# A change to a kernel

A Trainium2 kernel in raw Bass. Each change is traced through the code before it is run; then its result is given, and at the end why.

## The inputs

The reference program's inputs, by name, type and shape:

~~~text
L0_attn_hidden_states: float32 [1, 1024, 512]
L0_attn_in_proj_w: float32 [18560, 512]
L0_attn_conv_w: float32 [10240, 1, 4]
L0_attn_conv_b: float32 [10240]
L0_attn_dt_bias: float32 [128]
L0_attn_A_log: float32 [128]
L0_attn_D: float32 [128]
L0_attn_norm_weight: float32 [8192]
L0_attn_out_proj_w: float32 [512, 8192]
L0_ffn_W_base: float32 [512, 512]
L0_ffn_b_base: float32 [512]
L0_ffn_W_router: float32 [8, 512]
L0_ffn_A_stack: float32 [8, 16, 512]
L0_ffn_B_stack: float32 [8, 512, 16]
~~~

## The kernel

This version passes the check below. Parts that the changes do not touch are left out, as marked.

~~~python
from contextlib import ExitStack
import concourse.bass as bass
from concourse import mybir
ALU = mybir.AluOpType
ACT = mybir.ActivationFunctionType
AX = mybir.AxisListType.X
F32 = mybir.dt.float32
F32R = mybir.dt.float32r
BF16 = mybir.dt.bfloat16
P = 128
T = 1024
D = 512
KD = D // P
H = 128
HP = 64
G = 8
CH = 128
NC = T // CH
HALF = 512
CPH = HALF // CH
NT = H // 2
NE, RANK = 8, 16
SCALING = 32.0 / RANK
EPS = 1e-5
STEP_FLOOR = -120.0
GRID_MAGIC = 1.5 * 2.0 ** 14
MASKED = -30000.0
NPART = 3
ROWS = NPART * (1 + CPH)
def program(nc, x, w_tiles, w_bc, w_dt, prm, prm_bc, dt_bias, a_log, norm_w, w2, w_base, w_ra, w_lora_b, b_base, out):
    pos_parts = nc.dram_tensor("pos_parts", (H, 2 * NPART, T), BF16, kind="Internal").ap()
    neg_parts = nc.dram_tensor("neg_parts", (H, 2, 2 * NPART, HALF), BF16, kind="Internal").ap()
    decay_chunk = nc.dram_tensor("decay_chunk", (H, NC), F32, kind="Internal").ap()
    gated = nc.dram_tensor("gated", (NT, P, T), F32, kind="Internal").ap()
    ffn_gate = nc.dram_tensor("ffn_gate", (NC, P, D), F32, kind="Internal").ap()
    with ExitStack() as ctx:
        bank = [ctx.enter_context(nc.psum_tensor(f"bank{i}", [P, 512], F32)) for i in range(8)]
        def keep(name, shape, dt):
            return ctx.enter_context(nc.sbuf_tensor(name, shape, dt))
# ... lines 40 to 43 left out
        ident = keep("ident", [P, P], F32)
# ... lines 45 to 50 left out
def setup_block(nc, bank, xt_hi, xt_lo, dt_tok, decay_tok, ident, x, w_dt, dt_bias, a_log, w_base, w_ra,
                w_lora_b, b_base, pos_parts, neg_parts, decay_chunk, ffn_gate):
    RA = NE + NE * RANK
    with ExitStack() as ctx:
        def sb(name, shape, dt):
            return ctx.enter_context(nc.sbuf_tensor(name, shape, dt))
        def sem(name):
            return ctx.enter_context(nc.semaphore(name))
# ... lines 59 to 90 left out
        base = sb("base", [P, NC, D], F32)
# ... lines 92 to 95 left out
        first = sb("first", [P, NC, NE], F32)
# ... lines 97 to 130 left out
        V_Z = 2 * NC + 1 + 1 + 2
        V_W = V_Z + 1
        V_TAIL = V_W + 6 + 5 + 2 + 10 + 3 + 3
        V_LOGIT = V_TAIL + 2
        with nc.Block() as block:
# ... lines 136 to 158 left out
            def _(pool):
                pool.memset(ident[:], 0.0).then_inc(ident_made, 1)
                pool.wait_ge(ident_made, 1)
                pool.affine_select(out=ident[:], in_=ident[:], compare_op=ALU.not_equal, fill=1.0, base=0,
                                   pattern=[[-1, P]], channel_multiplier=1).then_inc(ident_made, 1)
                for buf, n in ((reset, CH), (reset8, NE)):
                    pool.memset(buf[:], 1.0).then_inc(resets_made, 1)
                pool.wait_ge(resets_made, 2)
                for buf in (reset, reset8):
                    pool.memset(buf[:, :, 0:1], 0.0).then_inc(resets_made, 1)
                for n, (s, hi, lo) in enumerate(((wdt_s, wdt_hi, wdt_lo), (wra_s, wra_hi, wra_lo), (wb_s, wb_hi, wb_lo))):
                    pool.wait_ge(wsplit_hi, n + 1)
                    pool.tensor_tensor(lo[:], s[:], hi[:].bitcast(F32), ALU.subtract).then_inc(wsplit_lo, 1)
# ... lines 172 to 316 left out
            def _(pe):
# ... lines 318 to 365 left out
                for t in range(NC):
                    if t >= 4:
                        pe.wait_ge(lora_added, t - 3)
                    pe.matmul(bank[t % 4][:], hmix_t[:, t * P:(t + 1) * P], lora_b[:], start=True, stop=True).then_inc(lora_psum, 1)
def for_each_tile(eng, start_group, tile):
    def group(j, last):
        start_group(j, last)
        with eng.Fori(0, G // 2 - 1) as g2:
            for par in range(2):
                tile(j, g2 * 2 + par, par, j * 8 + g2 * 2 + par, True, True, False)
        for par in range(2):
            g = G - 2 + par
            tile(j, g, par, j * 8 + g, not (last and par), not last, bool(par) and not last)
    with eng.Fori(0, G - 1) as j:
        group(j, False)
    group(G - 1, True)
def scan_block(nc, bank, xt_hi, xt_lo, dt_tok, decay_tok, ident, sumsq, w_tiles, w_bc, prm, prm_bc,
               pos_parts, neg_parts, decay_chunk, gated):
    with ExitStack() as ctx:
        def sb(name, shape, dt):
            return ctx.enter_context(nc.sbuf_tensor(name, shape, dt))
        def sem(name):
            return ctx.enter_context(nc.semaphore(name))
        proj, turn, expo, yoff, ydiag = bank[0:2], bank[2:4], bank[4:6], bank[6], bank[7]
# ... lines 390 to 392 left out
        g_t = sb("g_t", [P, T], F32)
        b_t = sb("b_t", [P, T], F32)
        w_s = sb("w_s", [P, KD, 2, P], F32)
        w_hi = [sb(f"w_hi{i}", [P, KD, 2, P], F32R) for i in range(2)]
        w_lo = [sb(f"w_lo{i}", [P, KD, 2, P], F32R) for i in range(2)]
        wbc_s = sb("wbc_s", [P, KD, 2, P], F32)
        wbc_hi = sb("wbc_hi", [P, KD, 2, P], F32R)
        wbc_lo = sb("wbc_lo", [P, KD, 2, P], F32R)
        prm_s = [sb(f"prm_s{i}", [P, 8], F32) for i in range(2)]
        prmbc_s = sb("prmbc_s", [P, 2, 8], F32)
        PAD = 3
        pre = [sb(f"pre{i}", [P, PAD + T], F32) for i in range(2)]
        conv = sb("conv", [P, T], F32)
        hs_t = [sb(f"hs_t{i}", [P, T], F32) for i in range(2)]
        sgate = [sb(f"sgate{i}", [P, T], F32) for i in range(2)]
        x_dt = sb("x_dt", [P, NC, 2, HP], F32)
        x_dec = sb("x_dec", [P, NC, 2, HP], F32)
        decay = [[sb(f"decay{h}{u}", [P, HALF], F32) for u in range(2)] for h in range(2)]
        state = sb("state", [P, NC, P], F32)
        from_start = sb("from_start", [P, T], F32)
        y = sb("y", [P, T], F32)
        sq = sb("sq", [P, T], F32)
        exp_r = [sb(f"exp_r{i}", [P, 2, T], BF16) for i in range(2)]
        exp_l = [sb(f"exp_l{i}", [P, 4, P], BF16) for i in range(2)]
        own_r = [sb(f"own_r{i}", [P, T], BF16) for i in range(2)]
        dec_s = [sb(f"dec_s{i}", [P, 2, NC], F32) for i in range(2)]
        sel = sb("sel", [P, 2, HP], BF16)
        ident_b = sb("ident_b", [P, P], BF16)
        causal = sb("causal", [P, CPH, CH], BF16)
        w_in = sem("w_in")
        wbc_in = sem("wbc_in")
        prm_in = sem("prm_in")
        rows_in = sem("rows_in")
        gated_out = sem("gated_out")
        consts = sem("scan_consts")
# ... lines 428 to 434 left out
        conv_step = sem("conv_step")
        silu_done = sem("silu_done")
        gate_done = sem("gate_done")
        bc_turned = sem("bc_turned")
        bc_copied = sem("bc_copied")
        c_moved = sem("c_moved")
        turned = sem("turned")
        x_done = sem("x_done")
        xdec_done = sem("xdec_done")
        expo_done = sem("expo_done")
        exp_done = sem("exp_done")
        mix_done = sem("mix_done")
        state_psum = sem("state_psum")
        state_step = sem("state_step")
        ydiag_done = sem("ydiag_done")
        yoff_done = sem("yoff_done")
        y_step = sem("y_step")
        sq_done = sem("sq_done")
        sumsq_done = sem("sumsq_done")
        HS = slice(0, HALF), slice(HALF, T)
        STATE_STEPS = 1 + 2 * (NC - 2)
        def conv_base(j, g):
            return j * 80 + g * 8 + 24
        def proj_base(j, g):
            return j * 36 + g * 4 + 8
        START = 1
        rings = (y_step, yoff_done, state_psum, sumsq_done, ydiag_done, xdec_done, exp_done, gated_out, state_step)
        with nc.Block() as block:
            @block.sync
            def _(sp):
# ... lines 465 to 475 left out
                sp.dma_start(w_s[:], w_tiles[0]).then_inc(w_in, 16)
                sp.dma_start(prm_s[0][:], prm[0]).then_inc(prm_in, 16)
                sp.dma_start(wbc_s[:], w_bc[0]).then_inc(wbc_in, 16)
                sp.dma_start(prmbc_s[:], prm_bc[0]).then_inc(wbc_in, 16)
                sp.wait_ge(consts, 16)
                load_rows(0, 0)
                sp.wait_ge(w_lo_done, 1)
                sp.dma_start(w_s[:], w_tiles[1]).then_inc(w_in, 16)
                def start_group(j, last):
                    if not last:
                        sp.wait_ge(wbc_lo_done, j + 1)
                        sp.wait_ge(conv_step, j * 80 + 24)
                        sp.dma_start(wbc_s[:], w_bc[j + 1]).then_inc(wbc_in, 16)
                        sp.dma_start(prmbc_s[:], prm_bc[j + 1]).then_inc(wbc_in, 16)
                def tile(j, g, par, q, has_next, has_second, makes_group):
                    if has_second:
                        sp.wait_ge(w_lo_done, q + 2)
                        sp.dma_start(w_s[:], w_tiles[q + 2]).then_inc(w_in, 16)
                    if has_next:
                        sp.wait_ge(y_step, START + q * 8)
                        sp.wait_ge(rows_in, q * 96 + 96)
                        sp.dma_start(prm_s[1 - par][:], prm[q + 1]).then_inc(prm_in, 16)
                        load_rows(q + 1, 1 - par)
                    sp.wait_ge(y_step, START + q * 8 + 8)
                    sp.dma_start(gated[q], y[:]).then_inc(gated_out, 16)
                for_each_tile(sp, start_group, tile)
                sp.wait_ge(gated_out, START + NT * 16)
            @block.gpsimd
            def _(pool):
                for ring in rings:
                    pool.sem_inc(ring, START)
                for i in range(2):
                    pool.memset(exp_r[i][:], 0.0).then_inc(consts, 1)
                    pool.memset(exp_l[i][:], 1.0).then_inc(consts, 1)
                    pool.memset(own_r[i][:], 0.0).then_inc(consts, 1)
                pool.memset(sel[:], 1.0).then_inc(consts, 1)
                pool.memset(causal[:], 0.0).then_inc(consts, 1)
                pool.wait_ge(consts, 8)
                for i in range(2):
                    v4 = exp_r[i][:].rearrange("r h (u c t) -> r (h u) c t", u=2, c=CPH)
                    n = 0
                    for part in range(2):
                        for a in range(NPART):
# ... lines 519 to 523 left out
                            n += 1
                            ins.then_inc(exp_const if n < 6 else consts, 1)
                pool.affine_select(out=sel[:, 0, :], in_=sel[:, 0, :], compare_op=ALU.is_ge, fill=0.0,
                                   base=2 * NPART - 1, pattern=[[0, HP]], channel_multiplier=-1).then_inc(consts, 1)
                pool.affine_select(out=sel[:, 1, :], in_=sel[:, 1, :], compare_op=ALU.is_ge, fill=0.0,
                                   base=-2 * NPART, pattern=[[0, HP]], channel_multiplier=1).then_inc(consts, 1)
                pool.affine_select(out=causal[:], in_=causal[:], compare_op=ALU.is_ge, fill=MASKED, base=0,
                                   pattern=[[0, CPH], [1, CH]], channel_multiplier=-1).then_inc(consts, 1)
                pool.tensor_copy(ident_b[:], ident[:]).then_inc(consts, 1)
                pool.memset(pre[0][:, 0:PAD], 0.0).then_inc(consts, 1)
                pool.memset(pre[1][:, 0:PAD], 0.0).then_inc(consts, 1)
                pool.memset(y[:], 0.0).then_inc(consts, 1)
                pool.memset(sumsq[:], 0.0).then_inc(consts, 1)
                def split_low(n, buf):
                    pool.wait_ge(w_hi_done, n)
                    pool.tensor_tensor(w_lo[buf][:], w_s[:], w_hi[buf][:].bitcast(F32), ALU.subtract).then_inc(w_lo_done, 1)
                def split_low_bc(n):
                    pool.wait_ge(wbc_hi_done, n)
                    pool.tensor_tensor(wbc_lo[:], wbc_s[:], wbc_hi[:].bitcast(F32), ALU.subtract).then_inc(wbc_lo_done, 1)
                def add_squares(n, slot):
                    for u in range(2):
                        pool.wait_ge(sq_done, n + u + 1)
                        dst = sumsq[:, slot, HS[u]]
                        pool.tensor_tensor(dst, dst, sq[:, HS[u]], ALU.add).then_inc(sumsq_done, 1)
                split_low(1, 0)
                split_low_bc(1)
                split_low(2, 1)
                pool.wait_ge(consts, 18)
                def start_group(j, last):
                    pass
                def tile(j, g, par, q, has_next, has_second, makes_group):
                    for u in range(2):
                        pool.wait_ge(x_done, q * 2 + u + 1)
                        pool.wait_ge(state_psum, START + q * 2)
                        pool.tensor_tensor(x_dec[:, CPH * u:CPH * (u + 1)], x_dt[:, CPH * u:CPH * (u + 1)],
                                           decay_tok[:, CPH * u:CPH * (u + 1), bass.ds(q * 2, 2)].unsqueeze(3)
                                           .to_broadcast([P, CPH, 2, HP]), ALU.mult).then_inc(xdec_done, 1)
                    if makes_group:
                        split_low_bc(j + 2)
                    if has_second:
                        pool.wait_ge(proj_done, proj_base(j, g))
                        split_low(q + 3, par)
                    pool.wait_ge(sumsq_done, START + q * 2)
                    add_squares(q * 2, g)
                for_each_tile(pool, start_group, tile)
                pool.wait_ge(sumsq_done, START + NT * 2)
                add_squares(NT * 2, 0)
            @block.scalar
            def _(act):
                def split_high(n, buf):
                    act.wait_ge(w_in, n * 16)
                    act.activation(w_hi[buf][:], w_s[:], ACT.Copy).then_inc(w_hi_done, 1)
                def split_high_bc(n):
                    act.wait_ge(wbc_in, n * 32)
                    act.activation(wbc_hi[:], wbc_s[:], ACT.Copy).then_inc(wbc_hi_done, 1)
                def evacuate(n, u, dst):
                    act.wait_ge(proj_done, n + 1)
                    act.activation(dst[:, PAD + u * HALF:PAD + (u + 1) * HALF], proj[u][:], ACT.Copy).then_inc(proj_free, 1)
                def silu_conv(n, u, dst):
                    act.wait_ge(conv_step, n + 7 + u)
                    act.activation(dst[:, HS[u]], conv[:, HS[u]], ACT.Silu).then_inc(silu_done, 1)
                def silu_gate(n, u, dst):
                    act.wait_ge(proj_done, n + 1)
                    act.activation(dst[:, HS[u]], proj[u][:], ACT.Silu).then_inc(proj_free, 1)
                def squares(q2):
                    for u in range(2):
                        act.wait_ge(sumsq_done, START + q2)
                        act.activation(sq[:, HS[u]], y[:, HS[u]], ACT.Square).then_inc(sq_done, 1)
                def make_bc(j):
                    act.wait_ge(conv_step, j * 80 + 8)
                    for i in range(2):
                        for u in range(2):
                            evacuate(j * 36 + 4 + 2 * i + u, u, pre[i])
                    act.wait_ge(bc_copied, j * 4)
                    act.wait_ge(c_moved, j)
                    for i, dst in enumerate((b_t, c_next)):
                        for u in range(2):
                            silu_conv(j * 80 + 8 + 8 * i, u, dst)
                split_high(1, 0)
                split_high_bc(1)
                act.wait_ge(consts, 18)
                for u in range(2):
                    evacuate(u, u, pre[0])
                for u in range(2):
                    silu_gate(2 + u, u, sgate[0])
                for u in range(2):
                    silu_conv(0, u, hs_t[0])
                split_high(2, 1)
                make_bc(0)
                def start_group(j, last):
                    act.wait_ge(silu_done, j * 20 + 6)
                    act.wait_ge(yoff_done, START + j * 16)
                    act.activation(c_t[:], c_next[:], ACT.Copy).then_inc(c_moved, 1)
                def tile(j, g, par, q, has_next, has_second, makes_group):
                    act.wait_ge(ydiag_done, START + q * 2)
                    for u in range(2):
                        for h in range(2):
                            act.wait_ge(expo_done, q * 6 + 2 * u + h + 1)
                            act.activation(decay[h][u][:], expo[h][:], ACT.Exp).then_inc(exp_done, 1)
                        if has_next:
                            if u == 0:
                                act.wait_ge(conv_step, conv_base(j, g))
                            evacuate(proj_base(j, g) + u, u, pre[0])
                    act.wait_ge(y_step, START + q * 8)
                    for u in range(2):
                        act.wait_ge(expo_done, q * 6 + 5 + u)
                        act.activation(from_start[:, HS[u]], expo[u][:], ACT.Exp).then_inc(exp_done, 1)
                    if makes_group:
                        split_high_bc(j + 2)
                    if has_next:
                        silu_gate(proj_base(j, g) + 2, 0, sgate[1 - par])
                    squares(q * 2)
                    if has_second:
                        act.wait_ge(proj_done, proj_base(j, g))
                        split_high(q + 3, par)
                    if has_next:
                        for u in range(2):
                            silu_conv(conv_base(j, g), u, hs_t[1 - par])
                        silu_gate(proj_base(j, g) + 3, 1, sgate[1 - par])
                    if makes_group:
                        make_bc(j + 1)
                for_each_tile(act, start_group, tile)
                act.wait_ge(y_step, START + NT * 8)
                squares(NT * 2)
            @block.vector
            def _(dve):
                def convolve(n, src, taps, ready, earlier_silu):
                    for s in range(4):
                        for u in range(2):
                            out = conv[:, HS[u]]
                            tap = 3 - s
                            inp = src[:, u * HALF + tap:u * HALF + tap + HALF]
                            if s == 0:
                                dve.wait_ge(proj_free, ready + u)
                                if earlier_silu is not None:
                                    dve.wait_ge(silu_done, earlier_silu + u)
                                ins = dve.tensor_scalar(out, inp, taps[:, 3:4], taps[:, 4:5], ALU.mult, ALU.add)
                            else:
                                dve.wait_ge(conv_step, n + 2 * (s - 1) + u + 1)
                                ins = dve.scalar_tensor_tensor(out=out, in0=inp, scalar=taps[:, tap:tap + 1], in1=out,
                                                               op0=ALU.mult, op1=ALU.add)
                            ins.then_inc(conv_step, 1)
                def scale_by_dt(q, u):
                    dve.wait_ge(turned, q * 2 + u + 1)
                    dve.tensor_tensor(x_dt[:, CPH * u:CPH * (u + 1)],
                                      turn[u][:].rearrange("s (c h p) -> s c h p", c=CPH, h=2),
                                      dt_tok[:, CPH * u:CPH * (u + 1), bass.ds(q * 2, 2)].unsqueeze(3)
                                      .to_broadcast([P, CPH, 2, HP]), ALU.mult).then_inc(x_done, 1)
# ... lines 672 to 685 left out
                def finish(q, par, u):
                    cols = HS[u]
                    b = q * 8 + 4 * u
                    first = CH if u == 0 else 0
                    at = slice(u * HALF + first, (u + 1) * HALF)
                    if u == 0:
                        dve.wait_ge(sq_done, q * 2 + 2)
                        dve.wait_ge(gated_out, START + q * 16)
                    dve.wait_ge(ydiag_done, START + q * 2 + u + 1)
                    dve.scalar_tensor_tensor(out=y[:, cols], in0=hs_t[par][:, cols], scalar=prm_s[par][:, 5:6],
                                             in1=ydiag[:], op0=ALU.mult, op1=ALU.add).then_inc(y_step, 1)
                    dve.wait_ge(yoff_done, START + q * 2 + u + 1)
                    dve.wait_ge(exp_done, START + q * 6 + 5 + u)
                    dve.tensor_tensor(from_start[:, at], from_start[:, at], yoff[:, first:], ALU.mult).then_inc(y_step, 1)
                    dve.wait_ge(y_step, START + b + 2)
                    dve.tensor_tensor(y[:, at], y[:, at], from_start[:, at], ALU.add).then_inc(y_step, 1)
                    dve.wait_ge(y_step, START + b + 3)
                    dve.tensor_tensor(y[:, cols], y[:, cols], sgate[par][:, cols], ALU.mult).then_inc(y_step, 1)
                dve.wait_ge(consts, 18)
                dve.wait_ge(prm_in, 16)
                def convolve_bc(j):
                    dve.wait_ge(wbc_in, j * 32 + 32)
                    for i in range(2):
                        convolve(j * 80 + 8 + 8 * i, pre[i], prmbc_s[:, i, :], j * 36 + 5 + 2 * i, j * 20 + 1 + 2 * i)
                convolve(0, pre[0], prm_s[0], 1, None)
                convolve_bc(0)
                def start_group(j, last):
                    for u in range(2):
                        dve.wait_ge(bc_turned, j * 4 + u + 1)
                        dve.tensor_copy(b_tok[:, CPH * u:CPH * (u + 1), :].rearrange("t c n -> t (c n)"),
                                        turn[u][:]).then_inc(bc_copied, 1)
                    for u in range(2):
                        dve.wait_ge(bc_turned, j * 4 + u + 3)
                        dve.tensor_copy(g_t[:, HS[u]], turn[u][:]).then_inc(bc_copied, 1)
                def tile(j, g, par, q, has_next, has_second, makes_group):
                    dve.wait_ge(bc_copied, j * 4 + 4)
                    dve.wait_ge(xdec_done, START + q * 2)
                    for u in range(2):
                        scale_by_dt(q, u)
                    for u in range(2):
                        for h in range(2):
                            dve.wait_ge(exp_done, START + q * 6 + 2 * u + h + 1)
                            dve.tensor_tensor(decay[h][u][:], decay[h][u][:], g_t[:, HS[u]],
                                              ALU.mult).then_inc(mix_done, 1)
                    if has_next:
                        dve.wait_ge(prm_in, q * 16 + 32)
                        convolve(conv_base(j, g), pre[0], prm_s[1 - par], proj_base(j, g) + 1, j * 20 + g * 2 + 5)
                    dve.wait_ge(rows_in, q * 96 + 96)
                    chain_states(q, par, 0, NC - 1)
                    for u in range(2):
                        finish(q, par, u)
                    if makes_group:
                        convolve_bc(j + 1)
                for_each_tile(dve, start_group, tile)
            @block.tensor
            def _(pe):
                def project(n, side, u, hi, lo):
                    if not (isinstance(n, int) and n < 2):
                        pe.wait_ge(proj_free, n - 1)
                    terms = [(w, xx, k) for w, xx in ((hi, xt_hi), (lo, xt_hi), (hi, xt_lo)) for k in range(KD)]
                    for i, (w, xx, k) in enumerate(terms):
                        mm = pe.matmul(proj[u][:], w[:, k, side, :], xx[:, k, HS[u]], start=(i == 0), stop=(i == len(terms) - 1))
                    mm.then_inc(proj_done, 1)
                def turn_tile(src, u):
                    for i in range(CPH):
                        c = CPH * u + i
                        mm = pe.transpose(turn[u][:, i * P:(i + 1) * P], src[:, c * CH:(c + 1) * CH], ident[:])
                    return mm
                def exponents(q, par, h, u):
                    pe.matmul(expo[h][:], ident_b[:], causal[:].rearrange("s c l -> s (c l)"), start=True, stop=False)
                    pe.matmul(expo[h][:], exp_l[par][:, 2 * h + u, :], exp_r[par][:, h, HS[u]], start=False,
                              stop=True).then_inc(expo_done, 1)
                def new_states(q, u):
                    pe.wait_ge(xdec_done, START + q * 2 + u + 1)
                    for i in range(min(CPH, NC - 1 - CPH * u)):
                        c = CPH * u + i
                        mm = pe.matmul(turn[u][:, i * P:(i + 1) * P], b_tok[:, c, :],
                                       x_dec[:, c].rearrange("t h p -> t (h p)"), start=True, stop=True)
                    mm.then_inc(state_psum, 1)
                def in_chunk(q, u):
                    pe.wait_ge(y_step, START + q * 8 + u)
                    for h in range(2):
                        pe.wait_ge(mix_done, q * 4 + 2 * u + h + 1)
                        for i in range(CPH):
                            c = CPH * u + i
                            mm = pe.matmul(ydiag[h * HP:(h + 1) * HP, i * CH:(i + 1) * CH], x_dt[:, c, h, :],
                                           decay[h][u][:, i * CH:(i + 1) * CH], start=True, stop=True)
                    mm.then_inc(ydiag_done, 1)
                def off_chunk(q, u):
                    if u:
                        pe.wait_ge(y_step, START + q * 8 + 2)
                    for i in range(CPH):
                        c = CPH * u + i
                        if c == 0:
                            continue
                        pe.wait_ge(state_step, START + q * STATE_STEPS + (1 if c == 1 else 2 * c - 1))
                        mm = pe.matmul(yoff[:, i * CH:(i + 1) * CH], state[:, c, :], c_t[:, c * CH:(c + 1) * CH],
                                       start=True, stop=True)
                    mm.then_inc(yoff_done, 1)
                def project_bc(j):
                    pe.wait_ge(wbc_lo_done, j + 1)
                    for n, (side, u) in enumerate(((0, 0), (0, 1), (1, 0), (1, 1))):
                        project(j * 36 + 4 + n, side, u, wbc_hi, wbc_lo)
                pe.wait_ge(w_lo_done, 1)
                for n, (side, u) in enumerate(((0, 0), (0, 1), (1, 0), (1, 1))):
                    project(n, side, u, w_hi[0], w_lo[0])
                project_bc(0)
                pe.wait_ge(consts, 18)
                def start_group(j, last):
                    pe.wait_ge(state_step, START + j * 8 * STATE_STEPS)
                    for u in range(2):
                        pe.wait_ge(silu_done, j * 20 + 3 + u)
                        turn_tile(b_t, u).then_inc(bc_turned, 1)
                    for u in range(2):
                        pe.wait_ge(silu_done, j * 20 + 5 + u)
                        pe.wait_ge(bc_copied, j * 4 + u + 1)
                        for i in range(CPH):
                            c = CPH * u + i
                            cols = slice(c * CH, (c + 1) * CH)
                            mm = pe.matmul(turn[u][:, i * P:(i + 1) * P], b_t[:, cols], c_next[:, cols], start=True, stop=True)
                        mm.then_inc(bc_turned, 1)
                def tile(j, g, par, q, has_next, has_second, makes_group):
                    def project_next(side, u):
                        if has_next:
                            project(proj_base(j, g) + 2 * side + u, side, u, w_hi[1 - par], w_lo[1 - par])
                    for h in range(2):
                        pe.wait_ge(rows_in, q * 96 + 96)
                        pe.wait_ge(exp_done, START + q * 6)
                        exponents(q, par, h, 0)
                    pe.wait_ge(bc_copied, j * 4 + 4)
                    pe.wait_ge(state_step, START + q * STATE_STEPS)
                    for u in range(2):
                        pe.wait_ge(silu_done, j * 20 + g * 2 + 5 + u)
                        turn_tile(hs_t[par], u).then_inc(turned, 1)
                    if has_next:
                        pe.wait_ge(w_lo_done, q + 2)
                    project_next(0, 0)
                    for h in range(2):
                        pe.wait_ge(exp_done, START + q * 6 + 1 + h)
                        exponents(q, par, h, 1)
                    project_next(0, 1)
                    for u in range(2):
                        pe.wait_ge(exp_done, START + q * 6 + 3 + u)
                        pe.matmul(expo[u][:], sel[:].rearrange("r h p -> r (h p)"), own_r[par][:, HS[u]],
                                  start=True, stop=True).then_inc(expo_done, 1)
                    pe.wait_ge(x_done, q * 2 + 2)
                    new_states(q, 0)
                    project_next(1, 0)
                    new_states(q, 1)
                    in_chunk(q, 0)
                    pe.wait_ge(c_moved, j + 1)
                    off_chunk(q, 0)
                    project_next(1, 1)
                    in_chunk(q, 1)
                    off_chunk(q, 1)
                    if makes_group:
                        project_bc(j + 1)
                for_each_tile(pe, start_group, tile)
def output_block(nc, bank, sumsq, norm_w, w2, gated, ffn_gate, x, out):
    with ExitStack() as ctx:
        def sb(name, shape, dt):
            return ctx.enter_context(nc.sbuf_tensor(name, shape, dt))
        def sem(name):
            return ctx.enter_context(nc.semaphore(name))
# ... lines 850 to 901 left out
            def _(pool):
                pool.memset(ones[:], 1.0).then_inc(c0, 1)
                pool.memset(zero_b[:], 0.0).then_inc(c0, 1)
                pool.memset(eps_col[:], EPS).then_inc(c0, 1)
                with pool.Fori(0, NT // 2) as q2:
                    for par in range(2):
                        q = q2 * 2 + par
                        pool.wait_ge(w2hi_done, q + 1)
                        pool.tensor_tensor(w2_lo[par][:], w2_s[par][:], w2_hi[par][:].bitcast(F32),
                                           ALU.subtract).then_inc(w2lo_done, 1)
            @block.scalar
            def _(act):
                act.wait_ge(c0, 3)
                for n in range(2 * G):
                    act.wait_ge(ssq_done, n + 1)
                    act.activation(rms[:, n // 2, (n % 2) * HALF:(n % 2 + 1) * HALF], bank[n % 8][:], ACT.Sqrt,
                                   bias=eps_col[:], scale=1.0 / T).then_inc(root_done, 1)
                def high_parts(q, q2, par):
                    act.wait_ge(w2_in[par], q2 * 16 + 16)
                    act.activation(w2_hi[par][:], w2_s[par][:], ACT.Copy).then_inc(w2hi_done, 1)
                    act.wait_ge(normed, q + 1)
                    act.activation(yn_hi[par][:], yq[par][:], ACT.Copy).then_inc(yhi_done, 1)
                for q in range(2):
                    high_parts(q, 0, q)
                with act.Fori(1, NT // 2) as q2:
                    for par in range(2):
                        q = q2 * 2 + par
                        act.wait_ge(tile_done, q - 1)
                        high_parts(q, q2, par)
# ... lines 931 to 980 left out
def kernel(**inputs):
# ... lines 982 to 989 left out
    def stationary(rows):
        return rows.reshape(-1, P, KD, P).transpose(0, 3, 2, 1)
    def packs(first, second):
        return np.stack([stationary(first), stationary(second)], axis=3)
# ... lines 994 to 1028 left out
    aps = [nc.dram_tensor(f"in_{k}", v.shape, mybir.dt.from_np(v.dtype), kind="ExternalInput").ap() for k, v in arrays.items()]
    out = nc.dram_tensor("out_0", (NC, P, D), F32, kind="ExternalOutput").ap()
# ... lines 1031 to 1034 left out
~~~

## The check

Each version is built for the chip and then run in the instruction-level simulator with its race detector on. The run must end, and the outputs must be finite and agree with the reference within bounds. A version can fail by a data race, a semaphore race, a deadlock, NaN or inf, wrong values, a read of memory that it has not written, or a refusal by the build. The simulator fills memory that was never written with NaN and refuses most reads of bytes that still belong to an earlier tile. The race detector takes semaphore waits and drains, with what follows from them, as order. Queue order serves between TensorE's matmuls and transposes, except in the row-tile case below; on another engine it does not order a compute instruction's write after an earlier compute instruction's read, whatever the distance. It also counts as data races, when nothing orders them, two engines on one PSUM bank and 32-partition quadrant, reads included; two matmuls from different row tiles of one tiling mode into one bank and quadrant; and two Pool instructions in which different Q7 cores both read or both write the same 16 partitions, the cores being counted from each operand's start partition. A wait on an engine's compute instruction covers its earlier compute instructions. Most reads of SBUF or PSUM bytes last written under another tensor's name are refused, padding included.

## Change 1, to the kernel above

~~~diff
--- before.py
+++ after.py
@@ -24,7 +24,6 @@
 EPS = 1e-5
 STEP_FLOOR = -120.0
 GRID_MAGIC = 1.5 * 2.0 ** 14
-MASKED = -30000.0
 NPART = 3
 ROWS = NPART * (1 + CPH)
 def program(nc, x, w_tiles, w_bc, w_dt, prm, prm_bc, dt_bias, a_log, norm_w, w2, w_base, w_ra, w_lora_b, b_base, out):
@@ -372,10 +371,10 @@
         start_group(j, last)
         with eng.Fori(0, G // 2 - 1) as g2:
             for par in range(2):
-                tile(j, g2 * 2 + par, par, j * 8 + g2 * 2 + par, True, True, False)
+                tile(j, g2 * 2 + par, par, j * 8 + g2 * 2 + par, True, True, False, False)
         for par in range(2):
             g = G - 2 + par
-            tile(j, g, par, j * 8 + g, not (last and par), not last, bool(par) and not last)
+            tile(j, g, par, j * 8 + g, not (last and par), not last, not par and not last, bool(par) and not last)
     with eng.Fori(0, G - 1) as j:
         group(j, False)
     group(G - 1, True)
@@ -417,8 +416,7 @@
         own_r = [sb(f"own_r{i}", [P, T], BF16) for i in range(2)]
         dec_s = [sb(f"dec_s{i}", [P, 2, NC], F32) for i in range(2)]
         sel = sb("sel", [P, 2, HP], BF16)
-        ident_b = sb("ident_b", [P, P], BF16)
-        causal = sb("causal", [P, CPH, CH], BF16)
+        causal = sb("causal", [P, CPH, CH], F32)
         w_in = sem("w_in")
         wbc_in = sem("wbc_in")
         prm_in = sem("prm_in")
@@ -442,6 +440,7 @@
         x_done = sem("x_done")
         xdec_done = sem("xdec_done")
         expo_done = sem("expo_done")
+        expo_free = sem("expo_free")
         exp_done = sem("exp_done")
         mix_done = sem("mix_done")
         state_psum = sem("state_psum")
@@ -452,13 +451,16 @@
         sq_done = sem("sq_done")
         sumsq_done = sem("sumsq_done")
         HS = slice(0, HALF), slice(HALF, T)
+        LAST = G - 1
         STATE_STEPS = 1 + 2 * (NC - 2)
+        def proj_base(j, g):
+            return j * 36 + g * 4 + (12 if isinstance(g, int) and g == LAST else 8)
         def conv_base(j, g):
-            return j * 80 + g * 8 + 24
-        def proj_base(j, g):
-            return j * 36 + g * 4 + 8
+            return j * 80 + g * 8 + (40 if isinstance(g, int) and g == LAST else 24)
+        def silu_base(j, g):
+            return j * 20 + g * 2 + (10 if isinstance(g, int) and g == LAST else 6)
         START = 1
-        rings = (y_step, yoff_done, state_psum, sumsq_done, ydiag_done, xdec_done, exp_done, gated_out, state_step)
+        rings = (y_step, yoff_done, state_psum, sumsq_done, ydiag_done, xdec_done, exp_done, expo_free, gated_out, state_step)
         with nc.Block() as block:
             @block.sync
             def _(sp):
@@ -477,17 +479,17 @@
                 sp.dma_start(prm_s[0][:], prm[0]).then_inc(prm_in, 16)
                 sp.dma_start(wbc_s[:], w_bc[0]).then_inc(wbc_in, 16)
                 sp.dma_start(prmbc_s[:], prm_bc[0]).then_inc(wbc_in, 16)
-                sp.wait_ge(consts, 16)
+                sp.wait_ge(consts, 15)
                 load_rows(0, 0)
                 sp.wait_ge(w_lo_done, 1)
                 sp.dma_start(w_s[:], w_tiles[1]).then_inc(w_in, 16)
                 def start_group(j, last):
                     if not last:
                         sp.wait_ge(wbc_lo_done, j + 1)
-                        sp.wait_ge(conv_step, j * 80 + 24)
+                        sp.wait_ge(conv_step, j * 80 + 16)
                         sp.dma_start(wbc_s[:], w_bc[j + 1]).then_inc(wbc_in, 16)
                         sp.dma_start(prmbc_s[:], prm_bc[j + 1]).then_inc(wbc_in, 16)
-                def tile(j, g, par, q, has_next, has_second, makes_group):
+                def tile(j, g, par, q, has_next, has_second, starts_group, ends_group):
                     if has_second:
                         sp.wait_ge(w_lo_done, q + 2)
                         sp.dma_start(w_s[:], w_tiles[q + 2]).then_inc(w_in, 16)
@@ -509,7 +511,7 @@
                     pool.memset(exp_l[i][:], 1.0).then_inc(consts, 1)
                     pool.memset(own_r[i][:], 0.0).then_inc(consts, 1)
                 pool.memset(sel[:], 1.0).then_inc(consts, 1)
-                pool.memset(causal[:], 0.0).then_inc(consts, 1)
+                pool.memset(causal[:], 1.0).then_inc(consts, 1)
                 pool.wait_ge(consts, 8)
                 for i in range(2):
                     v4 = exp_r[i][:].rearrange("r h (u c t) -> r (h u) c t", u=2, c=CPH)
@@ -527,9 +529,8 @@
                                    base=2 * NPART - 1, pattern=[[0, HP]], channel_multiplier=-1).then_inc(consts, 1)
                 pool.affine_select(out=sel[:, 1, :], in_=sel[:, 1, :], compare_op=ALU.is_ge, fill=0.0,
                                    base=-2 * NPART, pattern=[[0, HP]], channel_multiplier=1).then_inc(consts, 1)
-                pool.affine_select(out=causal[:], in_=causal[:], compare_op=ALU.is_ge, fill=MASKED, base=0,
+                pool.affine_select(out=causal[:], in_=causal[:], compare_op=ALU.is_ge, fill=0.0, base=0,
                                    pattern=[[0, CPH], [1, CH]], channel_multiplier=-1).then_inc(consts, 1)
-                pool.tensor_copy(ident_b[:], ident[:]).then_inc(consts, 1)
                 pool.memset(pre[0][:, 0:PAD], 0.0).then_inc(consts, 1)
                 pool.memset(pre[1][:, 0:PAD], 0.0).then_inc(consts, 1)
                 pool.memset(y[:], 0.0).then_inc(consts, 1)
@@ -545,20 +546,20 @@
                         pool.wait_ge(sq_done, n + u + 1)
                         dst = sumsq[:, slot, HS[u]]
                         pool.tensor_tensor(dst, dst, sq[:, HS[u]], ALU.add).then_inc(sumsq_done, 1)
+                split_low_bc(1)
                 split_low(1, 0)
-                split_low_bc(1)
                 split_low(2, 1)
-                pool.wait_ge(consts, 18)
+                pool.wait_ge(consts, 17)
                 def start_group(j, last):
                     pass
-                def tile(j, g, par, q, has_next, has_second, makes_group):
+                def tile(j, g, par, q, has_next, has_second, starts_group, ends_group):
                     for u in range(2):
                         pool.wait_ge(x_done, q * 2 + u + 1)
                         pool.wait_ge(state_psum, START + q * 2)
                         pool.tensor_tensor(x_dec[:, CPH * u:CPH * (u + 1)], x_dt[:, CPH * u:CPH * (u + 1)],
                                            decay_tok[:, CPH * u:CPH * (u + 1), bass.ds(q * 2, 2)].unsqueeze(3)
                                            .to_broadcast([P, CPH, 2, HP]), ALU.mult).then_inc(xdec_done, 1)
-                    if makes_group:
+                    if starts_group:
                         split_low_bc(j + 2)
                     if has_second:
                         pool.wait_ge(proj_done, proj_base(j, g))
@@ -589,37 +590,40 @@
                     for u in range(2):
                         act.wait_ge(sumsq_done, START + q2)
                         act.activation(sq[:, HS[u]], y[:, HS[u]], ACT.Square).then_inc(sq_done, 1)
-                def make_bc(j):
-                    act.wait_ge(conv_step, j * 80 + 8)
+                def evacuate_bc(j):
                     for i in range(2):
                         for u in range(2):
-                            evacuate(j * 36 + 4 + 2 * i + u, u, pre[i])
-                    act.wait_ge(bc_copied, j * 4)
-                    act.wait_ge(c_moved, j)
+                            evacuate(j * 36 + 2 * i + u, u, pre[i])
+                def silu_bc(j):
                     for i, dst in enumerate((b_t, c_next)):
                         for u in range(2):
-                            silu_conv(j * 80 + 8 + 8 * i, u, dst)
+                            silu_conv(j * 80 + 8 * i, u, dst)
+                split_high_bc(1)
                 split_high(1, 0)
-                split_high_bc(1)
-                act.wait_ge(consts, 18)
+                act.wait_ge(consts, 17)
+                evacuate_bc(0)
+                act.wait_ge(conv_step, 8)
                 for u in range(2):
-                    evacuate(u, u, pre[0])
+                    evacuate(4 + u, u, pre[0])
+                silu_bc(0)
                 for u in range(2):
-                    silu_gate(2 + u, u, sgate[0])
+                    silu_gate(6 + u, u, sgate[0])
+                split_high(2, 1)
                 for u in range(2):
-                    silu_conv(0, u, hs_t[0])
-                split_high(2, 1)
-                make_bc(0)
+                    silu_conv(16, u, hs_t[0])
                 def start_group(j, last):
-                    act.wait_ge(silu_done, j * 20 + 6)
+                    act.wait_ge(silu_done, j * 20 + 4)
                     act.wait_ge(yoff_done, START + j * 16)
                     act.activation(c_t[:], c_next[:], ACT.Copy).then_inc(c_moved, 1)
-                def tile(j, g, par, q, has_next, has_second, makes_group):
+                def tile(j, g, par, q, has_next, has_second, starts_group, ends_group):
                     act.wait_ge(ydiag_done, START + q * 2)
                     for u in range(2):
                         for h in range(2):
                             act.wait_ge(expo_done, q * 6 + 2 * u + h + 1)
-                            act.activation(decay[h][u][:], expo[h][:], ACT.Exp).then_inc(exp_done, 1)
+                            act.activation(decay[h][u][:], expo[h][:], ACT.Relu, scale=-1.0).then_inc(expo_free, 1)
+                        for h in range(2):
+                            act.wait_ge(expo_free, START + q * 6 + 2 * u + h + 1)
+                            act.activation(decay[h][u][:], decay[h][u][:], ACT.Exp, scale=-1.0).then_inc(exp_done, 1)
                         if has_next:
                             if u == 0:
                                 act.wait_ge(conv_step, conv_base(j, g))
@@ -627,8 +631,8 @@
                     act.wait_ge(y_step, START + q * 8)
                     for u in range(2):
                         act.wait_ge(expo_done, q * 6 + 5 + u)
-                        act.activation(from_start[:, HS[u]], expo[u][:], ACT.Exp).then_inc(exp_done, 1)
-                    if makes_group:
+                        act.activation(from_start[:, HS[u]], expo[u][:], ACT.Exp).then_inc(expo_free, 1)
+                    if starts_group:
                         split_high_bc(j + 2)
                     if has_next:
                         silu_gate(proj_base(j, g) + 2, 0, sgate[1 - par])
@@ -636,12 +640,14 @@
                     if has_second:
                         act.wait_ge(proj_done, proj_base(j, g))
                         split_high(q + 3, par)
+                    if ends_group:
+                        silu_bc(j + 1)
                     if has_next:
                         for u in range(2):
                             silu_conv(conv_base(j, g), u, hs_t[1 - par])
                         silu_gate(proj_base(j, g) + 3, 1, sgate[1 - par])
-                    if makes_group:
-                        make_bc(j + 1)
+                    if starts_group:
+                        evacuate_bc(j + 1)
                 for_each_tile(act, start_group, tile)
                 act.wait_ge(y_step, START + NT * 8)
                 squares(NT * 2)
@@ -695,47 +701,52 @@
                     dve.scalar_tensor_tensor(out=y[:, cols], in0=hs_t[par][:, cols], scalar=prm_s[par][:, 5:6],
                                              in1=ydiag[:], op0=ALU.mult, op1=ALU.add).then_inc(y_step, 1)
                     dve.wait_ge(yoff_done, START + q * 2 + u + 1)
-                    dve.wait_ge(exp_done, START + q * 6 + 5 + u)
+                    dve.wait_ge(expo_free, START + q * 6 + 5 + u)
                     dve.tensor_tensor(from_start[:, at], from_start[:, at], yoff[:, first:], ALU.mult).then_inc(y_step, 1)
                     dve.wait_ge(y_step, START + b + 2)
                     dve.tensor_tensor(y[:, at], y[:, at], from_start[:, at], ALU.add).then_inc(y_step, 1)
                     dve.wait_ge(y_step, START + b + 3)
                     dve.tensor_tensor(y[:, cols], y[:, cols], sgate[par][:, cols], ALU.mult).then_inc(y_step, 1)
-                dve.wait_ge(consts, 18)
+                dve.wait_ge(consts, 17)
                 dve.wait_ge(prm_in, 16)
-                def convolve_bc(j):
+                def convolve_bc(j, i):
                     dve.wait_ge(wbc_in, j * 32 + 32)
-                    for i in range(2):
-                        convolve(j * 80 + 8 + 8 * i, pre[i], prmbc_s[:, i, :], j * 36 + 5 + 2 * i, j * 20 + 1 + 2 * i)
-                convolve(0, pre[0], prm_s[0], 1, None)
-                convolve_bc(0)
+                    first = isinstance(j, int) and j == 0 and i == 0
+                    convolve(j * 80 + 8 * i, pre[i], prmbc_s[:, i, :], j * 36 + 1 + 2 * i,
+                             None if first else j * 20 - 1 + 2 * i)
+                convolve_bc(0, 0)
+                convolve_bc(0, 1)
+                convolve(16, pre[0], prm_s[0], 5, 3)
                 def start_group(j, last):
                     for u in range(2):
                         dve.wait_ge(bc_turned, j * 4 + u + 1)
                         dve.tensor_copy(b_tok[:, CPH * u:CPH * (u + 1), :].rearrange("t c n -> t (c n)"),
-                                        turn[u][:]).then_inc(bc_copied, 1)
+                                        expo[u][:]).then_inc(bc_copied, 1)
                     for u in range(2):
                         dve.wait_ge(bc_turned, j * 4 + u + 3)
-                        dve.tensor_copy(g_t[:, HS[u]], turn[u][:]).then_inc(bc_copied, 1)
-                def tile(j, g, par, q, has_next, has_second, makes_group):
+                        dve.tensor_tensor(g_t[:, HS[u]], turn[u][:], causal[:].rearrange("s c l -> s (c l)"),
+                                          ALU.mult).then_inc(bc_copied, 1)
+                def tile(j, g, par, q, has_next, has_second, starts_group, ends_group):
                     dve.wait_ge(bc_copied, j * 4 + 4)
                     dve.wait_ge(xdec_done, START + q * 2)
                     for u in range(2):
                         scale_by_dt(q, u)
                     for u in range(2):
                         for h in range(2):
-                            dve.wait_ge(exp_done, START + q * 6 + 2 * u + h + 1)
+                            dve.wait_ge(exp_done, START + q * 4 + 2 * u + h + 1)
                             dve.tensor_tensor(decay[h][u][:], decay[h][u][:], g_t[:, HS[u]],
                                               ALU.mult).then_inc(mix_done, 1)
+                    if ends_group:
+                        convolve_bc(j + 1, 1)
                     if has_next:
                         dve.wait_ge(prm_in, q * 16 + 32)
-                        convolve(conv_base(j, g), pre[0], prm_s[1 - par], proj_base(j, g) + 1, j * 20 + g * 2 + 5)
+                        convolve(conv_base(j, g), pre[0], prm_s[1 - par], proj_base(j, g) + 1, silu_base(j, g) - 1)
                     dve.wait_ge(rows_in, q * 96 + 96)
                     chain_states(q, par, 0, NC - 1)
                     for u in range(2):
                         finish(q, par, u)
-                    if makes_group:
-                        convolve_bc(j + 1)
+                    if starts_group:
+                        convolve_bc(j + 1, 0)
                 for_each_tile(dve, start_group, tile)
             @block.tensor
             def _(pe):
@@ -746,14 +757,13 @@
                     for i, (w, xx, k) in enumerate(terms):
                         mm = pe.matmul(proj[u][:], w[:, k, side, :], xx[:, k, HS[u]], start=(i == 0), stop=(i == len(terms) - 1))
                     mm.then_inc(proj_done, 1)
-                def turn_tile(src, u):
+                def turn_tile(src, u, banks):
                     for i in range(CPH):
                         c = CPH * u + i
-                        mm = pe.transpose(turn[u][:, i * P:(i + 1) * P], src[:, c * CH:(c + 1) * CH], ident[:])
+                        mm = pe.transpose(banks[u][:, i * P:(i + 1) * P], src[:, c * CH:(c + 1) * CH], ident[:])
                     return mm
                 def exponents(q, par, h, u):
-                    pe.matmul(expo[h][:], ident_b[:], causal[:].rearrange("s c l -> s (c l)"), start=True, stop=False)
-                    pe.matmul(expo[h][:], exp_l[par][:, 2 * h + u, :], exp_r[par][:, h, HS[u]], start=False,
+                    pe.matmul(expo[h][:], exp_l[par][:, 2 * h + u, :], exp_r[par][:, h, HS[u]], start=True,
                               stop=True).then_inc(expo_done, 1)
                 def new_states(q, u):
                     pe.wait_ge(xdec_done, START + q * 2 + u + 1)
@@ -785,47 +795,48 @@
                 def project_bc(j):
                     pe.wait_ge(wbc_lo_done, j + 1)
                     for n, (side, u) in enumerate(((0, 0), (0, 1), (1, 0), (1, 1))):
-                        project(j * 36 + 4 + n, side, u, wbc_hi, wbc_lo)
+                        project(j * 36 + n, side, u, wbc_hi, wbc_lo)
+                project_bc(0)
                 pe.wait_ge(w_lo_done, 1)
                 for n, (side, u) in enumerate(((0, 0), (0, 1), (1, 0), (1, 1))):
-                    project(n, side, u, w_hi[0], w_lo[0])
-                project_bc(0)
-                pe.wait_ge(consts, 18)
+                    project(4 + n, side, u, w_hi[0], w_lo[0])
+                pe.wait_ge(consts, 17)
                 def start_group(j, last):
+                    pe.wait_ge(expo_free, START + j * 48)
                     pe.wait_ge(state_step, START + j * 8 * STATE_STEPS)
                     for u in range(2):
+                        pe.wait_ge(silu_done, j * 20 + 1 + u)
+                        turn_tile(b_t, u, expo).then_inc(bc_turned, 1)
+                    for u in range(2):
                         pe.wait_ge(silu_done, j * 20 + 3 + u)
-                        turn_tile(b_t, u).then_inc(bc_turned, 1)
-                    for u in range(2):
-                        pe.wait_ge(silu_done, j * 20 + 5 + u)
-                        pe.wait_ge(bc_copied, j * 4 + u + 1)
                         for i in range(CPH):
                             c = CPH * u + i
                             cols = slice(c * CH, (c + 1) * CH)
                             mm = pe.matmul(turn[u][:, i * P:(i + 1) * P], b_t[:, cols], c_next[:, cols], start=True, stop=True)
                         mm.then_inc(bc_turned, 1)
-                def tile(j, g, par, q, has_next, has_second, makes_group):
+                def tile(j, g, par, q, has_next, has_second, starts_group, ends_group):
                     def project_next(side, u):
                         if has_next:
                             project(proj_base(j, g) + 2 * side + u, side, u, w_hi[1 - par], w_lo[1 - par])
                     for h in range(2):
                         pe.wait_ge(rows_in, q * 96 + 96)
-                        pe.wait_ge(exp_done, START + q * 6)
+                        pe.wait_ge(bc_copied, j * 4 + 2)
+                        pe.wait_ge(expo_free, START + q * 6)
                         exponents(q, par, h, 0)
                     pe.wait_ge(bc_copied, j * 4 + 4)
                     pe.wait_ge(state_step, START + q * STATE_STEPS)
                     for u in range(2):
                         pe.wait_ge(silu_done, j * 20 + g * 2 + 5 + u)
-                        turn_tile(hs_t[par], u).then_inc(turned, 1)
+                        turn_tile(hs_t[par], u, turn).then_inc(turned, 1)
                     if has_next:
                         pe.wait_ge(w_lo_done, q + 2)
                     project_next(0, 0)
                     for h in range(2):
-                        pe.wait_ge(exp_done, START + q * 6 + 1 + h)
+                        pe.wait_ge(expo_free, START + q * 6 + 1 + h)
                         exponents(q, par, h, 1)
                     project_next(0, 1)
                     for u in range(2):
-                        pe.wait_ge(exp_done, START + q * 6 + 3 + u)
+                        pe.wait_ge(expo_free, START + q * 6 + 3 + u)
                         pe.matmul(expo[u][:], sel[:].rearrange("r h p -> r (h p)"), own_r[par][:, HS[u]],
                                   start=True, stop=True).then_inc(expo_done, 1)
                     pe.wait_ge(x_done, q * 2 + 2)
@@ -834,11 +845,11 @@
                     new_states(q, 1)
                     in_chunk(q, 0)
                     pe.wait_ge(c_moved, j + 1)
+                    project_next(1, 1)
                     off_chunk(q, 0)
-                    project_next(1, 1)
                     in_chunk(q, 1)
                     off_chunk(q, 1)
-                    if makes_group:
+                    if starts_group:
                         project_bc(j + 1)
                 for_each_tile(pe, start_group, tile)
 def output_block(nc, bank, sumsq, norm_w, w2, gated, ffn_gate, x, out):
~~~

### Trace

1. The diff, in order.
 - `MASKED` goes.
 - `for_each_tile` passes `starts_group` (g=6) and `ends_group` (g=7), both false in the last group.
 - `causal` becomes a 0/1 F32 mask and `ident_b` goes.
 - Semaphore `expo_free` is added and put in `rings`.
 - `proj_base`, `conv_base` and `silu_base` get their own offset for g=7.
 - SP: `consts` 15, `conv_step` j*80+16.
 - Pool: BC is split first; later BC splits move to g=6.
 - Act: BC comes first; decay becomes Relu then Exp; `evacuate_bc` runs at g=6 and `silu_bc` at g=7.
 - DVE: B convolution at the end of g=6, C convolution inside g=7; `g_t` is masked; b_tok is read from `expo`.
 - PE: B transposes go to banks 4 and 5; the mask matmul goes; new waits; `project_next(1, 1)` moves before `off_chunk(q, 0)`.

2. Constants. `ident_b` made one `consts` increment, so 18 becomes 17 and SP's 16 becomes 15. `causal` grows from 1024 to 2048 bytes per partition and `ident_b` frees 256, a net 768, which is small. Whether `MASKED` is used in left-out lines cannot be seen; the printed uses are all removed.

3. Decay arithmetic. Is exp safe without the mask? Act writes max(-e, 0), then exp(-that), which is exp(min(e, 0)) and at most 1. Future positions are zeroed by `g_t` times `causal`. The `fill=0.0` select over ones has the old select's pattern. The `g_t` operation has one PSUM input and one SBUF input, which is legal on VectorE. The in-place Exp waits for `expo_free` START+q*6+2u+h+1, the matching Relu. Closed.

4. Ring counts. Per tile, `exp_done` rises by 4 and `expo_free` by 4+2=6. DVE waits `START + q * 4 + 2 * u + h + 1`, and PE waits for expo_free q*6, +1+h and +3+u. Each PE wait covers the last reader of its bank. `finish` waits `expo_free, START + q * 6 + 5 + u`, the from_start Exp. These agree.

5. Banks 4 and 5 at group start. PE waits `expo_free, START + j * 48` (8 tiles of 6) before transposing into `expo`; DVE copies out and increments `bc_copied`; exponents then wait for j*4+2. The Gram matmuls into `turn` wait on state_step for the earlier readers, and `turn_tile(hs_t)` waits for bc_copied j*4+4. No unordered pair appears.

6. Prologue. PE's projections 0..3 are BC and 4..7 are tile 0. Project 2 waits for proj_free 1 (`evacuate(0)`), and project 4 waits for 3. Act evacuates 0..3, waits for conv_step 8 (B convolved), evacuates 4 and 5 into `pre[0]`, then does silu_bc. DVE's C convolution waits for silu_done 1 and 2, which silu_bc's B half gives after conv_step 7 and 8. Nothing act waits for before that depends on C. `convolve(16, ..., 5, 3)` needs proj_free 5 and 6 and silu_done 3 and 4. The prologue runs through.

7. Projection numbers, j=0. Tile g=0 projects 8..11 and g=6 projects 32..35. `project_bc(1)` at the end of g=6 takes 36..39, and g=7 starts at 28+12=40. These are consistent. The moved `project_next(1, 1)`, n=11 at g=0, waits for proj_free 10, given by act's evacuation of 9 in the u=1 part of the decay loop. That needs expo_done, earlier convolutions and PE's projection 9 (proj_done 10), which PE issues before n=11, so no cycle arises at g=0.

8. Ordinary convolutions. At g=0 act waits for conv_step 24, the end of tile 0's convolution (16..23). That was issued earlier on DVE, so the wait is met. A middle trip, g=3, waits for 48, reached by tile 2's convolution at base 40. At g=6 the wait is 72, reached by tile 5. `convolve` in g=6 then raises the count to 80.

9. The crossover, j=0. At the end of g=6, act runs `evacuate_bc(1)` after `silu_conv(72, 1, ..)` has waited for conv_step 80, so `pre[0]` is free. DVE then runs `convolve_bc(1, 0)` at base 80, raising conv_step to 88. Its first steps wait for silu_done 19 and 20, supplied by tile 7's two silus. After g=6, silu_done is 4+16=20 and conv_step is at most 88.

10. Tile g=7, q=7, j=0, with has_next and ends_group true. Is act's wait in the decay loop reachable? After the u=0 Relu and Exp pairs, act runs `if u == 0: act.wait_ge(conv_step, conv_base(j, g))`. g is the Python int 7, so the value is 56+40 = 96. `conv_step` is not in `rings` and starts at 0, so 96 needs the C convolution, 88..95.

11. Who supplies 89..96? DVE's `if ends_group: convolve_bc(j + 1, 1)`, placed after all four mixes. The u=1 mix with h=0 waits for `exp_done` START+28+3. That increment comes from act's u=1 Exp, which follows the blocked wait. DVE therefore stops before the C convolution while act waits for it.

12. Could another schedule avoid this? No: each engine follows its own program here, and a second cycle exists in any case. `convolve_bc(1, 1)` has `earlier_silu` = 20-1+2 = 21, so its first step waits for silu_done 21. silu_done is 20, and the 21st increment is the B half of `silu_bc(1)`, placed after act's decay loop. So act waits for C, and C waits for an act instruction behind that wait. Only the B convolution (88) was needed to free `pre[0]`; the new g=7 offset also counts C.

13. Remaining places. In-place decay writes are guarded by ydiag_done. SP's reload of `prmbc_s` at conv_step 16 follows both BC convolutions. `wbc_hi` is rewritten at g=6, after act's own evacuations proved its readers done. `b_t` and `c_next` are rewritten only in g=7. No fault met earlier is seen in tiles 0..6. The contents of chain_states and load_rows are left out and do not increment conv_step or silu_done in any printed use.

14. Weighing. The cycle at q=7 is certain on every schedule: act waits for conv_step 96, DVE waits for exp_done 32, and conv_step remains 88. Nothing traced before that point races or reads unwritten bytes. The forecast is a deadlock at the last tile of the first group.

Verdict before the run: it deadlocks (chance of passing: 3 in 100).

### Result

The version deadlocked.

~~~text
DeadlockException: Deadlock detected!
simulate(): machine quiescent with 9 timeline(s) still parked — deadlock:
  Core 0: DVE waits for ACT, ACT waits for DVE.
  The program has branches, so an instruction said to be still to come may never run.
  Core 0: DVE is stuck at I-3081 (TensorTensor, kernel.py:737): exp_done (Sem160) is 31 and must be >= 32. ACT I-1654 (Activation, kernel.py:626) adds 1 on each pass of its loop, and ACT is stuck in that loop at I-1977; 31 more instructions would add to it.
  Core 0: ACT is stuck at I-1977 (RegisterAlu, just before kernel.py:582): conv_step (Sem149) is 88 and must be >= 96. DVE I-2475 (TensorScalarPtr, kernel.py:666) adds 1 on each pass of its loop, and DVE is stuck in that loop at I-3081; 71 more instructions would add to it.
  Core 0: SP is stuck at I-6014 (FusedRegOps, just before kernel.py:502): y_step (Sem166) is 57 and must be >= 65. DVE I-2576 (TensorScalarPtr, kernel.py:701) adds 1 on each pass of its loop, and DVE is stuck in that loop at I-3081; 63 more instructions would add to it.
  Core 0: PE is stuck at I-4757 (Matmult, kernel.py:840): expo_free (Sem159) is 45 and must be >= 46. ACT I-1648 (Activation, kernel.py:623) adds 1 on each pass of its loop, and ACT is stuck in that loop at I-1977; 47 more instructions would add to 
~~~

## Trying a fix

Steps 10 to 12 found this fault: ACT's `conv_step` 88 against 96, DVE's `exp_done` 31 against 32. A repair can let the g=7 evacuation wait only for the B convolution, count 88. DVE's own base must stay 96, so the wait changes, not `conv_base`.

~~~diff
--- before.py
+++ after.py
@@ -627,5 +627,5 @@
                         if has_next:
                             if u == 0:
-                                act.wait_ge(conv_step, conv_base(j, g))
+                                act.wait_ge(conv_step, conv_base(j, g) - 8 if ends_group else conv_base(j, g))
                             evacuate(proj_base(j, g) + u, u, pre[0])
                     act.wait_ge(y_step, START + q * 8)
~~~

At g=7 the wait becomes j*80+88, which covers every reader of `pre[0]`; the C convolution reads `pre[1]`. ACT then finishes the decays and its B silus give silu_done 21 and 22, which C needs. The C silus give 23 and 24 for the tile's convolution at 96 to 103. No count or space changes. The risk is a fault in tile 7 or the next group that the deadlock hid; recounted numbers meet there, so a pass is likely. Chance of passing: 91 in 100.

The patched version passed the check.

The passing run confirms that asking for 8 less at `g = 7` ends the deadlock and that the recounted numbers hold through the later groups, in the simulator only, since the patched version was not run on a chip. The patch cures the fault: ACT still waits for the B convolution, the last reader of `pre[0]`. It gives up nothing of the change, and no other printed wait needs the same correction.

## Why change 1 failed

The rule comes from the code's counts: a wait, here one that frees a buffer, may ask only for increments that do not depend on anything behind it. Before the change the same line asked for 80 at `g = 7`, already reached by the `g = 6` convolution, and both BC convolutions came after tile 7's. A chip would hang too: the Trainium skill's page on debugging hangs lists unsatisfiable semaphore waits as a cause.

The trace in hindsight. The forecast of a deadlock was right. Steps 10 and 11 decided it, and they hold. The second cycle, in step 12, runs through the same ACT wait, so the one edit breaks both, and the patched version has neither. Steps 5 and 13 lean on `chain_states` and `load_rows`, which are left out; the passing run fits them but shows nothing about a chip.

To carry over. When a producer's work is reordered and its count offsets are renumbered, recompute each wait that uses the new base. One that frees a buffer must ask for at least the last reader of that buffer, and for any wait the increments up to its value must not depend on anything behind it.
